# A change to a kernel

A Trainium2 kernel in raw Bass. Each change is traced through the code before it is run; then its result is given, and at the end why.

## The inputs

From the reference program:

~~~python
kernel_name = 'mk_gps_d1_gnn_r8_8de486'
~~~

The reference program's inputs, by name, type and shape:

~~~text
x: float32 [6250, 512]
src: int32 [100000]
dst: int32 [100000]
L0_gnn_self_w: float32 [512, 512]
L0_gnn_self_b: float32 [512]
L0_gnn_neigh_w: float32 [512, 512]
L0_gnn_neigh_b: float32 [512]
L0_mix_Wq: float32 [512, 512]
L0_mix_bq: float32 [512]
L0_mix_Wk: float32 [512, 512]
L0_mix_bk: float32 [512]
L0_mix_Wv: float32 [512, 512]
L0_mix_bv: float32 [512]
L0_mix_Wo: float32 [512, 512]
L0_mix_bo: float32 [512]
L0_mix_W1: float32 [512, 256]
L0_mix_b1: float32 [256]
L0_mix_W2: float32 [256, 512]
L0_mix_b2: float32 [512]
L0_mix_g1: float32 [512]
L0_mix_be1: float32 [512]
L0_mix_g2: float32 [512]
L0_mix_be2: float32 [512]
L0_ffn_Wr: float32 [512, 8]
L0_ffn_br: float32 [8]
L0_ffn_W1: float32 [8, 512, 256]
L0_ffn_b1: float32 [8, 256]
L0_ffn_W2: float32 [8, 256, 512]
L0_ffn_b2: float32 [8, 512]
~~~

## The kernel

This version passes the check below. Parts that the changes do not touch are left out, as marked.

~~~python
from contextlib import ExitStack
import concourse.bass as bass
from concourse import mybir
F32 = mybir.dt.float32
F32R = mybir.dt.float32r
I32 = mybir.dt.int32
U32 = mybir.dt.uint32
ALU = mybir.AluOpType
ACT = mybir.ActivationFunctionType
AX = mybir.AxisListType
P = 128
EPS_LN = 1e-5
EPS_FLOW = 1e-6
class Flow:
    def __init__(self, sem, n=1):
        self.sem, self.n, self.credit = sem, n, 2 * n
    def after(self, t, k=None):
        return self.n * t + self.credit + (self.n if k is None else k)
    def freed(self, t):
        return self.n * t + self.n
class Transfers:
    def __init__(self, sems, k=1, credit=1):
        self.sems, self.k = sems, k
        self.credit = 16 * k * credit
    def after(self, t, s):
        return 16 // len(self.sems) * self.k * (t - s) + 16 * self.k + self.credit
    def freed(self, t, s):
        return 16 // len(self.sems) * self.k * (t - s) + self.credit
def give_credit(eng, flows):
    for f in flows:
        for sem in (f.sems if isinstance(f, Transfers) else [f.sem]):
            if f.credit:
                eng.sem_inc(sem, f.credit)
def stages(eng, tiles, *parts, first=0, period=2, peel=0):
    low, high = min(a for a, _ in parts), max(a for a, _ in parts)
    def turn(t, phase):
        for ahead, step in parts:
            if not isinstance(t, int) or first <= t + ahead < tiles:
                step(t + ahead, (phase + ahead) % period)
# ... lines 40 to 49 left out
def gps_layer_kernel(nc, x, src, dst, self_wT, self_b, neigh_wT, neigh_b, Wq, bq, Wk, bk, Wv, bv, Wo, bo,
                     W1, b1, W2, b2, g1, be1, g2, be2, Wr, br, E1, e1b, E2, e2b, out):
    N, D = x.shape
    EDGES = src.shape[0]
    TILES = (N + P - 1) // P
    NP = TILES * P
    TAIL = N - (TILES - 1) * P
    C = D // P
    H = 8
    DH = D // H
    HID = W1.shape[1]
    HC = HID // P
# ... lines 62 to 68 stand in the diff
    HT = (N + EXPERTS * (P - 1)) // P
# ... lines 70 to 79 stand in the diff
        return TAIL if isinstance(t, int) and t == TILES - 1 else P
    def tile_rows(d, t, rows=P):
        return d[bass.ds(t * P, rows), :]
    def dram(name, shape, dt=F32):
        return nc.dram_tensor(name, shape, dt, kind="Internal").ap()
    xn_d = dram("xn_d", [NP, D])
    self_d = dram("self_d", [NP, D])
    y_d = dram("y_d", [NP, D])
    q_d = dram("q_d", [NP, D])
# ... lines 89 to 92 left out
    xm_d = dram("xm_d", [NP, D])
# ... lines 94 to 96 left out
    def sem(name):
        live.append(nc.alloc_semaphore(name=name))
        return live[-1]
# ... lines 100 to 102 left out
            def _(e):
                nc.clear_and_free_semaphores(live)
        live.clear()
    def flow(name, n=1):
        return Flow(sem(name), n)
    def transfers(name, k=1, credit=1, period=2):
        return Transfers([sem(f"{name}{s}") for s in range(period)], k, credit)
    class Scope:
        def __init__(self):
            self.stack = ExitStack()
        def sb(self, name, shape, dt=F32):
            return self.stack.enter_context(nc.sbuf_tensor(name, shape, dt))
        def ps(self, name, shape, dt=F32):
            return self.stack.enter_context(nc.psum_tensor(name, shape, dt))
        def two(self, name, shape, dt=F32):
            return [self.sb(f"{name}{s}", shape, dt) for s in range(2)]
        def close(self):
            self.stack.close()
    def split_products(eng, bank, hi, lo, whi, wlo, n):
        last = None
        for c in range(n):
            for a, b in ((hi, whi), (hi, wlo), (lo, whi)):
                last = eng.matmul(bank, a[:, c, :], b[:, c, :], start=(c == 0 and a is hi and b is whi),
# ... lines 126 to 143 left out
    def scatter_step(e, dest, places, recs, rows, columns, to, rec, first, scat, f_slot):
        def scatter(t, s):
# ... lines 146 to 157 left out
    def scatter_records(e, dest, places, recs, rows, columns, to, rec, first, turns, scat, f_slot):
        scatter = scatter_step(e, dest, places, recs, rows, columns, to, rec, columns * first, scat, f_slot)
        for t in range(min(turns, 2)):
            scatter(t, t)
        if turns > 2:
            stages(e, turns, (0, scatter), first=2)
        for t in range(max(0, turns - 2), turns):
            e.wait_ge(scat.sems[t % 2], scat.after(t, t % 2))
    with top:
        G = Scope()
        SCAT = 17
# ... lines 169 to 174 stand in the diff
        ones = G.sb("ones", [P, P])
        zeros = G.sb("zeros", [P, D])
        consts = G.sb("consts", [P, 4])
        eps_c, mhalf = consts[:, 0:1], consts[:, 1:2]
        pace = G.sb("pace", [P, 4])
        both = G.sb("both", [P, TILES, 2 * EXPERTS])
        br_rows = G.sb("br_rows", [P, EXPERTS])
        expert_of_tile = G.sb("expert_of_tile", [1, ST], I32)
        Till = Scope()
        bucket_of_tile = Till.sb("bucket_of_tile", [1, RT], I32)
        b2_rows = Till.sb("b2_rows", [P, D])
        wr_pair = Till.sb("wr_pair", [P, C, 2, EXPERTS], F32R)
        Held = Scope()
        qsum = Held.sb("qsum", [P, D])
        ksum = Held.sb("ksum", [P, D])
        block_mask = Held.sb("block_mask", [P, P])
# ... lines 191 to 193 left out
        place_i = Held.sb("place_i", [P, EJ], I32)
        records = Held.sb("records", [P, EJ, 2], I32)
        to8 = Held.two("to8", [P, SCAT], I32)
        rec8 = Held.two("rec8", [P, 2 * SCAT], I32)
        M = Scope()
        wmix_hi = M.sb("wmix_hi", [P, C, D], F32R)
        wmix_lo = M.sb("wmix_lo", [P, C, D], F32R)
        scale_all = M.sb("scale_all", [P, TILES, H])
# ... lines 202 to 206 left out
        for scope, those in ((Wn, late), (A, early)):
            for n in those:
                whi[n] = scope.sb(f"whi_{n}", [P, C, D], F32R)
            R = Scope()
# ... lines 211 to 219 left out
        S = Scope()
# ... lines 221 to 233 left out
        steps = S.two("steps", [P, EJ])
# ... lines 235 to 247 left out
        stats = S.sb("stats", [P, TILES, 6])
# ... lines 249 to 295 left out
        HALF = EJ // 2
# ... lines 297 to 320 left out
                def load_x(t, s):
                    e.wait_ge(f_xs.sem, f_xs.freed(t))
                    e.dma_start(xs[s][:, :, :], x[bass.ds(XG * P * t, XG * P), :]
                                .rearrange("(g p) d -> p g d", p=P)).then_inc(xs_in.sems[s], 16)
# ... lines 325 to 547 left out
        B = Scope()
        X = B.two("X", [P, D])
        XN = B.two("XN", [P, D])
# ... lines 551 to 555 left out
        K = B.two("K", [P, D])
        V = B.two("V", [P, D])
        PT = [B.ps(f"PT{s}", [P, C, P]) for s in range(2)]
        PB = {n: B.ps(f"PB_{n}", [P, D]) for n in early}
        x_in = transfers("x_in")
# ... lines 561 to 572 left out
        flows = [x_in, xn_out, *outs.values(), f_xn, f_pt, f_hi, f_lo, f_prod, f_pre,
                 *f_made.values(), f_acc, f_slot, scat]
# ... lines 575 to 631 left out
            def _(e):
                scatter_records(e, rec_d, place_i, records, P, SCAT, to8, rec8, SCAT_A, SCAT_B, scat, f_slot)
# ... lines 634 to 669 left out
        K = Cs.two("Kc", [P, G7, D])
        V = Cs.two("Vc", [P, G7, D])
# ... lines 672 to 685 left out
        XN = Cs.two("XNc", [P, D])
# ... lines 687 to 695 left out
        PSO = Cs.ps("PSO", [P, D])
        PKV = Cs.ps("PKV", [P, C, P])
        PW = [Cs.ps(f"PW{s}", [P, D]) for s in range(2)]
        PT = Cs.ps("PTc", [P, C, P])
# ... lines 700 to 715 left out
        f_sum = flow("f_sum", 6)
# ... lines 717 to 722 left out
        xn_in, y_out, self_out = transfers("xn_inc"), transfers("y_outc"), transfers("self_outc")
        f_pt, f_hi, f_lo = flow("f_ptc"), flow("f_hic"), flow("f_loc")
        f_np, f_sp, f_y, f_so = flow("f_npc"), flow("f_spc"), flow("f_yc"), flow("f_soc")
        flows = [f_slot, scat, q_in, k_in, f_sum, f_use, q_in3, k_in3, v_in3, f_dot, f_exp, f_mul, f_kv,
                 xn_in, y_out, self_out, f_pt, f_hi, f_lo, f_np, f_sp, f_y, f_so]
# ... lines 728 to 731 left out
        with nc.Block() as block:
# ... lines 733 to 850 left out
                def load_xn(u, b):
                    if not_last(u):
                        e.wait_ge(f_pt.sem, f_pt.freed(u))
                        e.dma_start(XN[b][:, :], tile_rows(xn_d, u)).then_inc(xn_in.sems[b], 16)
# ... lines 855 to 886 left out
            def _(e):
# ... lines 888 to 993 left out
                for c in range(C):
                    for h in range(P // DH):
                        r = slice(h * DH, (h + 1) * DH)
                        ins = e.scalar_tensor_tensor(out=kv_blocks[r, c, :], in0=PKV[r, c, :],
                                                     scalar=e_inv[r, c * (P // DH) + h:c * (P // DH) + h + 1],
                                                     in1=block_mask[r, :], op0=ALU.mult, op1=ALU.mult)
                    ins.then_inc(s_kvn, 1)
                for c in range(C):
                    e.wait_ge(s_whi, c + 1)
                    e.tensor_tensor(wmix_lo[:, c, :], PW[c % 2][:, :], wmix_hi[:, c, :].bitcast(F32),
                                    ALU.subtract).then_inc(s_wlo, 1)
# ... lines 1005 to 1036 stand in the diff
        HL = Es.sb("HL", [P, HC, P], F32R)
        stats = Es.two("stats_e", [P, 6])
        mv = Es.two("mv_e", [P, 2])
        rs = Es.two("rs_e", [P, 1])
        sc = Es.sb("sc_e", [P, 1])
        PTQ = Es.ps("PTQ", [P, C, P])
        PTU = Es.ps("PTU", [P, C, P])
        PO = Es.ps("PO", [P, D])
        PH = Es.ps("PH", [P, D])
        PHT = Es.ps("PHT", [P, C, P])
# ... lines 1047 to 1052 stand in the diff
        s_v4 = sem("s_v4")
        f_slot = flow("f_slot_e", 2)
        scat = transfers("scat_e", SCAT_E, credit=0)
        x_in, xn_in, qs_in, xm_out = transfers("x_in4"), transfers("xn_in4"), transfers("qs_in4"), transfers("xm_out")
        f_qs = flow("f_qs")
        f_tq = flow("f_tq")
        f_qh = flow("f_qh")
        f_ql = flow("f_ql")
        f_po = flow("f_po")
        f_xnb = flow("f_xnb")
        f_y = flow("f_y")
        f_st = flow("f_st")
        f_mv = flow("f_mv4")
        f_rs = flow("f_rs4", 2)
        f_u = flow("f_u")
        f_tu = flow("f_tu")
        f_uh = flow("f_uh")
        f_ul = flow("f_ul")
        f_ph = flow("f_ph")
        f_hb = flow("f_hb")
        f_hg = flow("f_hg")
        f_th = flow("f_th")
        f_hh = flow("f_hh")
        f_hl = flow("f_hl")
        f_pf = flow("f_pf")
        f_sum = flow("f_sum4")
# ... lines 1079 to 1084 stand in the diff
                give_credit(e, flows)
                e.dma_start(raw1[:, :, :], W1.rearrange("(c p) n -> p c n", p=P)).then_inc(s_in4, 16)
                e.dma_start(raw2[:, :, :], W2.rearrange("(c p) n -> p c n", p=P)).then_inc(s_in4, 16)
                e.dma_start(wr_raw[:, :, :], Wr.rearrange("(c p) n -> p c n", p=P)).then_inc(s_in4, 16)
                e.dma_start(br_raw[:, :], br.rearrange("(a n) -> a n", a=1)).then_inc(s_in4, 16)
                e.dma_start(g2col[:, :], g2).then_inc(s_in4, 16)
                e.dma_start(be2col[:, :], be2).then_inc(s_in4, 16)
                e.dma_start(b1raw[:, :], b1.rearrange("(a n) -> a n", a=1)).then_inc(s_in4, 16)
                e.dma_start(brow2[:, 0, :], bo.rearrange("(a n) -> a n", a=1)).then_inc(s_in4, 16)
                e.dma_start(brow2[:, 1, :], b2.rearrange("(a n) -> a n", a=1)).then_inc(s_in4, 16)
                def load_qs(t, s):
                    e.wait_ge(f_tq.sem, f_tq.freed(t))
                    e.dma_start(QS[s][:, :], tile_rows(q_d, t)).then_inc(qs_in.sems[s], 16)
                def load_x(t, s):
                    rows = rows_of(t)
                    e.wait_ge(f_sum.sem, f_sum.freed(t))
                    e.dma_start(X[s][0:rows, :], tile_rows(x, t, rows)).then_inc(x_in.sems[s], 16)
                def load_xn(t, s):
                    e.wait_ge(f_y.sem, f_y.freed(t))
                    e.dma_start(XN[s][:, :], tile_rows(xn_d, t)).then_inc(xn_in.sems[s], 16)
# ... lines 1105 to 1113 stand in the diff
                                       SCAT * (SCAT_A + SCAT_B + SCAT_C), scat, f_slot)
                def root(t, s):
                    e.wait_ge(f_mv.sem, f_mv.after(t))
                    e.wait_ge(f_u.sem, f_u.freed(t))
                    e.wait_ge(f_rs.sem, f_rs.after(t - 1))
# ... lines 1119 to 1129 stand in the diff
            def _(e):
                e.wait_ge(s_in4, 16 * 9)
                e.matmul(PO[:, :], ones[0:1, :], brow2[:, 0, :], start=True, stop=True)
                e.matmul(PF[:, :], ones[0:1, :], brow2[:, 1, :], start=True, stop=True)
                e.matmul(PR[:, 0:EXPERTS], ones[0:1, :], br_raw[:, :], start=True, stop=True)
                e.wait_ge(s_wide4, C)
                e.matmul(PH[:, 0:HID], ones[0:1, :], b1raw[:, :], start=True, stop=False)
                for c in range(C):
                    mm = e.matmul(PH[:, 0:HID], be2_wide[:, c, :], raw1[:, c, :], start=False, stop=(c == C - 1))
                mm.then_inc(s_mm4, 1)
                e.wait_ge(s_v4, 4)
                def turn_u(t, s):
                    e.wait_ge(f_u.sem, f_u.after(t))
                    e.wait_ge(f_ul.sem, f_ul.after(t - 1))
                    for c in range(C):
                        mm = e.transpose(PTU[:, c, :], U[:, c * P:(c + 1) * P], ident[:, :])
                    mm.then_inc(f_tu.sem, 1)
                def attention(t, s):
                    e.wait_ge(f_ql.sem, f_ql.after(t))
                    e.wait_ge(f_y.sem, f_y.after(t - 1))
                    split_products(e, PO[:, :], QH[s], QL[s], wmix_hi, wmix_lo, C).then_inc(f_po.sem, 1)
                def first_products(t, s):
                    e.wait_ge(f_ul.sem, f_ul.after(t))
                    e.wait_ge(f_hb.sem, f_hb.after(t - 1))
                    split_products(e, PH[:, 0:HID], UH[s], UL[s], w1_hi, w1_lo, C).then_inc(f_ph.sem, 1)
                def turn_q(t, s):
                    e.wait_ge(f_qs.sem, f_qs.after(t))
                    e.wait_ge(f_ql.sem, f_ql.after(t - 1))
                    for c in range(C):
                        mm = e.transpose(PTQ[:, c, :], QS[s][:, c * P:(c + 1) * P], ident[:, :])
                    mm.then_inc(f_tq.sem, 1)
                def second_products(t, s):
                    e.wait_ge(f_hl.sem, f_hl.after(t))
                    e.wait_ge(f_xm.sem, f_xm.after(t - 1))
                    split_products(e, PF[:, :], HH, HL, w2_hi, w2_lo, HC).then_inc(f_pf.sem, 1)
                def turn_hidden(t, s):
                    e.wait_ge(f_hg.sem, f_hg.after(t))
                    e.wait_ge(f_hl.sem, f_hl.after(t - 1))
# ... lines 1168 to 1177 stand in the diff
                        .then_inc(s_hi4, 1)
                e.activation(wr_pair[:, :, 0, :], wr_raw[:, :, :], ACT.Copy).then_inc(s_hi4, 1)
                for c in range(HC):
                    e.activation(w2_hi[:, c, :], raw2[:, c, :], ACT.Copy).then_inc(s_hi4, 1)
                def high_u(t, s):
                    e.wait_ge(f_tu.sem, f_tu.after(t))
                    e.wait_ge(f_ph.sem, f_ph.freed(t))
                    e.activation(UH[s][:, :, :], PTU[:, :, :], ACT.Copy).then_inc(f_uh.sem, 1)
                def gelu(t, s):
                    e.wait_ge(f_hb.sem, f_hb.after(t))
                    e.wait_ge(f_th.sem, f_th.freed(t))
                    e.activation(HG[s][:, :], HB[:, :], ACT.Gelu).then_inc(f_hg.sem, 1)
                def high_q(t, s):
                    e.wait_ge(f_tq.sem, f_tq.after(t))
                    e.wait_ge(f_po.sem, f_po.freed(t))
                    e.activation(QH[s][:, :, :], PTQ[:, :, :], ACT.Copy).then_inc(f_qh.sem, 1)
                def high_hidden(t, s):
# ... lines 1195 to 1201 stand in the diff
                for c in range(C):
                    e.tensor_scalar(be2_wide[:, c, :], ones[:, :], be2col[:, c:c + 1], None, ALU.mult)\
                        .then_inc(s_wide4, 1)
                e.wait_ge(s_hi4, C + 1 + HC)
                for c in range(C):
                    e.scalar_tensor_tensor(out=w1_lo[:, c, :], in0=raw1[:, c, :], scalar=g2col[:, c:c + 1],
                                           in1=w1_hi[:, c, :].bitcast(F32), op0=ALU.mult, op1=ALU.subtract)
                e.tensor_tensor(w2_lo[:, :, :], raw2[:, :, :], w2_hi[:, :, :].bitcast(F32), ALU.subtract)
# ... lines 1210 to 1216 left out
                def low(to, bank, hi, f_high, f_low, t):
                    e.wait_ge(f_high.sem, f_high.after(t))
                    e.tensor_tensor(to[:, :, :], bank, hi[:, :, :].bitcast(F32), ALU.subtract)\
                        .then_inc(f_low.sem, 1)
                def low_u(t, s):
                    low(UL[s], PTU[:, :, :], UH[s], f_uh, f_ul, t)
                def low_q(t, s):
                    low(QL[s], PTQ[:, :, :], QH[s], f_qh, f_ql, t)
                def low_hidden(t, s):
                    low(HL, PHT[:, 0:HC, :], HH, f_hh, f_hl, t)
                def scaled_q(t, s):
                    e.wait_ge(qs_in.sems[s], qs_in.after(t, s))
                    rows = QS[s][:, :].rearrange("p (h d) -> p h d", h=H)
                    e.tensor_tensor(rows, rows, scale_all[:, bass.ds(t, 1), :].rearrange("p t h -> p (t h)")
                                    .unsqueeze(2).broadcast_to([P, H, DH]), ALU.mult).then_inc(f_qs.sem, 1)
                def xn_with_bias(t, s):
                    e.wait_ge(xn_in.sems[s], xn_in.after(t, s))
                    e.tensor_tensor(XN[s][:, :], XN[s][:, :], bo_rows[:, :], ALU.add).then_inc(f_xnb.sem, 1)
                def y_statistics(t, s):
# ... lines 1236 to 1245 left out
                def bias(t, s):
                    e.wait_ge(f_ph.sem, f_ph.after(t))
                    e.wait_ge(f_hg.sem, f_hg.after(t - 1))
                    e.tensor_tensor(HB[:, :], PH[:, 0:HID], b1_rows[:, :], ALU.add).then_inc(f_hb.sem, 1)
                def normal(t, s):
                    e.wait_ge(f_rs.sem, f_rs.after(t))
                    e.wait_ge(f_tu.sem, f_tu.after(t - 1))
                    e.tensor_scalar(U[:, :], Y[s][:, :], mv[s][:, 0:1], rs[s][:, :], ALU.subtract, ALU.mult)\
                        .then_inc(f_u.sem, 1)
                def sum_up(t, s):
                    e.wait_ge(x_in.sems[s], x_in.after(t, s))
                    e.wait_ge(xm_out.sems[s], xm_out.freed(t, s))
                    e.tensor_tensor(XM[s][:, :], X[s][:, :], Y[s][:, :], ALU.add).then_inc(f_sum.sem, 1)
                def mixed(t, s):
# ... lines 1260 to 1285 stand in the diff
        f_pace = flow("f_pace")
        g_in = [transfers(f"g_in{j}_", credit=0) for j in range(GRP)]
# ... lines 1288 to 1302 stand in the diff
                       allow_small_or_imprecise_dtypes=True).then_inc(s_cols, 1)
                e.wait_ge(s_table, 16)
                def gather(t, s):
                    e.wait_ge(f_emm.sem, f_emm.freed(t))
                    e.wait_ge(f_from.sem, f_from.after(t))
                    e.wait_ge(f_pace.sem, f_pace.after(t - 1))
                    e.tensor_tensor(pace[:, 1:2], zeros[:, 0:1], zeros[:, 1:2], ALU.add).then_inc(f_pace.sem, 1)
                    for j in range(GRP):
# ... lines 1311 to 1317 stand in the diff
                    e.wait_ge(f_hot.sem, f_hot.after(t))
                    for j in range(GRP):
                        e.wait_ge(g_in[j].sems[s], g_in[j].after(t, s))
# ... lines 1321 to 1327 stand in the diff
                e.tensor_copy(row_f[:, :], table[:, :, 1]).then_inc(s_rowf, 1)
                e.wait_ge(s_rowf, 1)
                e.wait_ge(s_cols, 1)
                e.tensor_copy(PC[:, :], columns[:, :]).then_inc(s_rowf, 1)
                e.wait_ge(s_rowf, 2)
                def hot(t, s):
                    e.wait_ge(f_emm.sem, f_emm.freed(t))
                    e.tensor_tensor(onehot[s][:, :, :], PC[:, :].unsqueeze(1).broadcast_to([P, GRP, P]),
                                    row_f[:, bass.ds(GRP * t, GRP)].unsqueeze(2).broadcast_to([P, GRP, P]),
                                    ALU.is_equal).then_inc(f_hot.sem, 1)
# ... lines 1338 to 1354 stand in the diff
        Z = Es.two("Ze", [P, D])
        ZH = Es.two("ZHe", [P, C, P], F32R)
        ZL = Es.two("ZLe", [P, C, P], F32R)
        stats1 = Es.two("stats1", [P, 6])
        mv1 = Es.two("mv1", [P, 2])
        rs1 = Es.two("rs1", [P, 1])
        sc1 = Es.sb("sc1", [P, 1])
        nb1 = Es.two("nb1", [P, 1])
        nb0 = Es.sb("nb0", [P, 1])
        PTZ = [Es.ps(f"PTZ{s}", [P, C, P]) for s in range(2)]
        PLG = [Es.ps(f"PLG{s}", [P, D]) for s in range(2)]
# ... lines 1366 to 1377 left out
        flows = [xm_in, x1_out, z_out, f_xb, f_x1, f_st1, f_mv1, f_rs1, f_z, f_tz, f_zh, f_zl, f_lg, f_la]
        with nc.Block() as block:
            @block.sync
            def _(e):
# ... lines 1382 to 1385 left out
                def store(t, s):
                    e.wait_ge(f_x1.sem, f_x1.after(t))
                    e.dma_start(tile_rows(zx_d, t)[:, D:2 * D], agg[:, bass.ds(t * D, D)]).then_inc(x1_out.sems[s], 16)
# ... lines 1389 to 1396 left out
            def _(e):
                def bias(t, s):
                    e.wait_ge(xm_in.sems[s], xm_in.after(t, s))
                    e.tensor_tensor(XM[s][:, :], XM[s][:, :], b2_rows[:, :], ALU.add).then_inc(f_xb.sem, 1)
# ... lines 1401 to 1413 left out
            def _(e):
# ... lines 1415 to 1420 left out
                def router(t, s):
                    e.wait_ge(f_zl.sem, f_zl.after(t))
                    e.wait_ge(f_la.sem, f_la.freed(t))
                    for c in range(C):
                        for a in (ZH, ZL):
                            mm = e.matmul(PLG[s][:, 0:2 * EXPERTS], a[s][:, c, :],
# ... lines 1427 to 1448 left out
            def _(e):
                def x1_of(t, s):
                    rows = agg[:, bass.ds(t * D, D)]
# ... lines 1452 to 1454 left out
                def x1_statistics(t, s):
                    rows = agg[:, bass.ds(t * D, D)]
# ... lines 1457 to 1460 left out
                def spread(t, s):
                    e.wait_ge(f_st1.sem, f_st1.after(t))
                    e.wait_ge(f_z.sem, f_z.freed(t))
                    e.memset(pace[:, 0:1], 0.0)
                    e.bn_aggr(mv1[s][:, :], stats1[s][:, :]).then_inc(f_mv1.sem, 1)
                def low_z(t, s):
                    e.wait_ge(f_zh.sem, f_zh.after(t))
                    e.tensor_tensor(ZL[s][:, :, :], PTZ[s][:, :, :], ZH[s][:, :, :].bitcast(F32), ALU.subtract)\
                        .then_inc(f_zl.sem, 1)
# ... lines 1470 to 1475 stand in the diff
        e1_hi = W.sb("e1_hi", [P, EXPERTS, C, HID], F32R)
        e1_lo = W.sb("e1_lo", [P, EXPERTS, C, HID], F32R)
        e2_hi = W.sb("e2_hi", [P, EXPERTS, HC, D], F32R)
        e1b_rows = W.sb("e1b_rows", [P, EXPERTS, HID])
        e2b_rows = W.sb("e2b_rows", [P, EXPERTS, D])
        slot_tok = W.sb("slot_tok", [P, ST], I32)
        slot_w = W.sb("slot_w", [P, ST])
        ONCE = 7
        BATCHES = 2 * TILES // ONCE
# ... lines 1485 to 1526 left out
        PL = F2.ps("PL", [P, 2, HT, 2])
# ... lines 1528 to 1723 left out
        ROUND = 8
        from_m = F3.sb("from_m", [P, ROUND], I32)
        w_m = F3.sb("w_m", [P, ROUND])
        ZX = [F3.sb(f"ZX{s}", [P, 2 * D]) for s in range(ROUND)]
        ZH = F3.sb("ZHm", [P, 2, C, P], F32R)
        ZL = F3.sb("ZLm", [P, 2, C, P], F32R)
        HB = F3.sb("HBm", [P, 2, HID])
        HH = F3.sb("HHm", [P, 2, HC, P], F32R)
        HL = F3.sb("HLm", [P, 2, HC, P], F32R)
        PTZ = [F3.ps(f"PTZm{s}", [P, C, P]) for s in range(2)]
        PH = [F3.ps(f"PHm{s}", [P, D]) for s in range(2)]
        PHT = [F3.ps(f"PHTm{s}", [P, C, P]) for s in range(2)]
        PY = [F3.ps(f"PYm{s}", [P, D]) for s in range(2)]
# ... lines 1737 to 1741 left out
        f_from = flow("f_fromm")
# ... lines 1743 to 1746 left out
        f_hb = flow("f_hbm")
        f_hr = flow("f_hrm")
        f_th = flow("f_thm")
        f_hh = flow("f_hhm")
        f_hl = flow("f_hlm")
        f_y = flow("f_ym")
        f_yo = flow("f_yom")
        flows = [sum_out, z_in, f_ab, f_paced, f_from, f_tz, f_zh, f_zl, f_h, f_hb, f_hr, f_th, f_hh, f_hl, f_y, f_yo]
# ... lines 1755 to 1760 left out
            def _(e):
                give_credit(e, flows)
                for half in range(2):
                    e.dma_start(zx2_d[N:NP, half * D:(half + 1) * D], zeros[0:NP - N, :]).then_inc(s_none, 16)
                e.wait_ge(s_none, 32)
# ... lines 1766 to 1830 left out
                def turn_hidden(t, s):
                    e.wait_ge(f_hr.sem, f_hr.after(t))
                    e.wait_ge(f_hl.sem, f_hl.freed(t))
                    for m in range(HC):
                        mm = e.transpose(PHT[s % 2][:, m, :], HB[:, s % 2, m * P:(m + 1) * P], ident[:, :])
                    mm.then_inc(f_th.sem, 1)
# ... lines 1837 to 1882 left out
                def low_hidden(t, s):
                    e.wait_ge(f_hh.sem, f_hh.after(t))
                    e.tensor_tensor(HL[:, s % 2, :, :], PHT[s % 2][:, 0:HC, :], HH[:, s % 2, :, :].bitcast(F32),
                                    ALU.subtract).then_inc(f_hl.sem, 1)
# ... lines 1887 to 1916 left out
~~~

## The check

Each version is built for the chip and then run in the instruction-level simulator with its race detector on. The run must end, and the outputs must be finite and agree with the reference within bounds. A version can fail by a data race, a semaphore race, a deadlock, NaN or inf, wrong values, a read of memory that it has not written, or a refusal by the build. The simulator fills memory that was never written with NaN and refuses most reads of bytes that still belong to an earlier tile.

## Change 1, to the kernel above

~~~diff
--- before.py
+++ after.py
@@ -62,7 +62,7 @@
     EXPERTS = E1.shape[0]
     EJ = -(-EDGES // P)
     FILL = P * EJ - EDGES
-    GRP = 7
+    GRP = 6
     ETILES = (EDGES - TILES) // P + TILES + 1
     ETILES += -ETILES % GRP
     GROUPS = EXPERTS + 1
@@ -70,10 +70,10 @@
     HT += HT % 2
     ST = 2 * HT
     NOROW = 200
-    RT = ETILES + 1
+    RT = ETILES + 2
     PAIRS = (TILES + 1) // 2
     PACK = 4096
-    PADS = 6
+    PADS = 4
     assert RT % PADS == 0 and RT % 2 == 0
     assert 0 < FILL < EJ < PACK and FILL <= P and EJ % 2 == 0 and TILES % 2 == 1
     def rows_of(t):
@@ -169,6 +169,10 @@
         SCAT_TURNS = EJ // SCAT
         SCAT_A, SCAT_B, SCAT_C = 1, 18, 19
         SCAT_E, SCAT_LAST = 4, 34
+        FUSED = 17
+        FRONT = TILES - FUSED
+        STEPS = 8
+        assert FRONT == SCAT_LAST - 2 and FUSED * STEPS < ETILES // GRP
         assert SCAT_E * SCAT_LAST == SCAT * (SCAT_TURNS - SCAT_A - SCAT_B - SCAT_C)
         assert SCAT * SCAT_TURNS == EJ
         ident = G.sb("ident", [P, P])
@@ -1005,32 +1009,37 @@
         Cs.close()
         Wn.close()
         clear_semaphores()
+        R = Scope()
+        agg = R.sb("agg", [P, TILES * D])
+        Wm = Scope()
+        w1_hi = Wm.sb("w1_hi", [P, C, HID], F32R)
+        w1_lo = Wm.sb("w1_lo", [P, C, HID], F32R)
+        w2_hi = Wm.sb("w2_hi", [P, HC, D], F32R)
+        w2_lo = Wm.sb("w2_lo", [P, HC, D], F32R)
+        b1_rows = Wm.sb("b1_rows", [P, HID])
+        bo_rows = Wm.sb("bo_rows", [P, D])
+        Once = Scope()
+        raw1 = Once.sb("w1_raw", [P, C, HID])
+        raw2 = Once.sb("w2_raw", [P, HC, D])
+        g2col = Once.sb("g2col", [P, C])
+        be2col = Once.sb("be2col", [P, C])
+        be2_wide = Once.sb("be2_wide", [P, C, P])
+        wr_raw = Once.sb("wr_raw", [P, C, EXPERTS])
+        br_raw = Once.sb("br_raw", [1, EXPERTS])
+        b1raw = Once.sb("b1raw", [1, HID])
+        brow2 = Once.sb("brow2", [1, 2, D])
+        Once.close()
         Es = Scope()
-        w1_hi = Es.sb("w1_hi", [P, C, HID], F32R)
-        w1_lo = Es.sb("w1_lo", [P, C, HID], F32R)
-        w2_hi = Es.sb("w2_hi", [P, HC, D], F32R)
-        w2_lo = Es.sb("w2_lo", [P, HC, D], F32R)
-        b1_rows = Es.sb("b1_rows", [P, HID])
-        bo_rows = Es.sb("bo_rows", [P, D])
-        raw1 = Es.sb("w1_raw", [P, C, HID])
-        raw2 = Es.sb("w2_raw", [P, HC, D])
-        g2col = Es.sb("g2col", [P, C])
-        be2col = Es.sb("be2col", [P, C])
-        be2_wide = Es.sb("be2_wide", [P, C, P])
-        wr_raw = Es.sb("wr_raw", [P, C, EXPERTS])
-        br_raw = Es.sb("br_raw", [1, EXPERTS])
-        b1raw = Es.sb("b1raw", [1, HID])
-        brow2 = Es.sb("brow2", [1, 2, D])
+        QH = Es.two("QH", [P, C, P], F32R)
+        QL = Es.two("QL", [P, C, P], F32R)
+        UH = Es.two("UH", [P, C, P], F32R)
+        UL = Es.two("UL", [P, C, P], F32R)
         X = Es.two("Xe", [P, D])
         XN = Es.two("XNe", [P, D])
         Y = Es.two("Ye", [P, D])
         XM = Es.two("XMe", [P, D])
         QS = Es.two("QSe", [P, D])
         U = Es.sb("Ue", [P, D])
-        QH = Es.two("QH", [P, C, P], F32R)
-        QL = Es.two("QL", [P, C, P], F32R)
-        UH = Es.two("UH", [P, C, P], F32R)
-        UL = Es.two("UL", [P, C, P], F32R)
         HB = Es.sb("HB", [P, HID])
         HG = Es.two("HG", [P, HID])
         HH = Es.sb("HH", [P, HC, P], F32R)
@@ -1047,6 +1056,7 @@
         PF = Es.ps("PF", [P, D])
         PR = Es.ps("PR", [P, D])
         s_in4 = sem("s_in4")
+        s_agg = sem("s_agg")
         s_wide4 = sem("s_wide4")
         s_mm4 = sem("s_mm4")
         s_hi4 = sem("s_hi4")
@@ -1079,6 +1089,8 @@
         f_xm = flow("f_xm")
         flows = [f_slot, scat, x_in, xn_in, qs_in, xm_out, f_qs, f_tq, f_qh, f_ql, f_po, f_xnb, f_y, f_st, f_mv, f_rs, f_u,
                  f_tu, f_uh, f_ul, f_ph, f_hb, f_hg, f_th, f_hh, f_hl, f_pf, f_sum, f_xm]
+        AGG_LOADS = 7
+        assert TILES % AGG_LOADS == 0
         with nc.Block() as block:
             @block.sync
             def _(e):
@@ -1105,9 +1117,10 @@
                 def store(t, s):
                     e.wait_ge(f_xm.sem, f_xm.after(t))
                     e.dma_start(tile_rows(xm_d, t), XM[s][:, :]).then_inc(xm_out.sems[s], 16)
-                stages(e, TILES, (6, load_qs), (4, load_xn), (3, load_x), (0, store))
+                stages(e, FRONT, (6, load_qs), (4, load_xn), (3, load_x), (0, store))
                 for s in range(2):
-                    e.wait_ge(xm_out.sems[s], xm_out.after(TILES - 1 - s, (TILES - 1 - s) % 2))
+                    e.wait_ge(xm_out.sems[s], xm_out.after(FRONT - 1 - s, (FRONT - 1 - s) % 2))
+                e.wait_ge(s_agg, 16 * AGG_LOADS)
             @block.gpsimd
             def _(e):
                 scatter = scatter_step(e, rec_d, place_i, records, P, SCAT_E, to8, rec8,
@@ -1119,11 +1132,15 @@
                     e.tensor_tensor(sc[:, :], mv[s][:, 1:2], eps_c, ALU.add).then_inc(f_rs.sem, 1)
                     e.wait_ge(f_rs.sem, f_rs.after(t, 1))
                     e.tensor_tensor(rs[s][:, :], sc[:, :], mhalf, ALU.pow).then_inc(f_rs.sem, 1)
+                def root_of_front(t, s):
+                    if not isinstance(t, int) or t < FRONT:
+                        root(t, s)
+                for t in range(2):
+                    scatter(t, t)
                 for t in range(2):
                     root(t, t)
-                    scatter(t, t)
-                stages(e, SCAT_LAST, (0, root), (0, scatter), first=2)
-                stages(e, TILES, (0, root), first=SCAT_LAST)
+                    scatter(t + 2, t)
+                stages(e, SCAT_LAST, (0, scatter), (-2, root_of_front), first=4)
                 for s in range(2):
                     e.wait_ge(scat.sems[s], scat.after(SCAT_LAST - 1 - s, (SCAT_LAST - 1 - s) % 2))
             @block.tensor
@@ -1168,10 +1185,15 @@
                     for m in range(HC):
                         mm = e.transpose(PHT[:, m, :], HG[s][:, m * P:(m + 1) * P], ident[:, :])
                     mm.then_inc(f_th.sem, 1)
-                stages(e, TILES, (1, turn_u), (3, attention), (1, first_products), (4, turn_q),
+                stages(e, FRONT, (1, turn_u), (3, attention), (1, first_products), (4, turn_q),
                        (0, second_products), (1, turn_hidden))
             @block.scalar
             def _(e):
+                for i in range(AGG_LOADS):
+                    n = TILES // AGG_LOADS
+                    e.dma_start(agg[:, i * n * D:(i + 1) * n * D].rearrange("p (t d) -> p t d", d=D),
+                                self_d[i * n * P:(i + 1) * n * P, :].rearrange("(t p) d -> p t d", p=P))\
+                        .then_inc(s_agg, 16)
                 e.wait_ge(s_in4, 16 * 9)
                 for c in range(C):
                     e.activation(w1_hi[:, c, :], raw1[:, c, :], ACT.Copy, scale=g2col[:, c:c + 1])\
@@ -1195,7 +1217,7 @@
                     e.wait_ge(f_th.sem, f_th.after(t))
                     e.wait_ge(f_pf.sem, f_pf.after(t - 1))
                     e.activation(HH[:, :, :], PHT[:, 0:HC, :], ACT.Copy).then_inc(f_hh.sem, 1)
-                stages(e, TILES, (1, high_u), (1, gelu), (4, high_q), (1, high_hidden))
+                stages(e, FRONT, (1, high_u), (1, gelu), (4, high_q), (1, high_hidden))
             @block.vector
             def _(e):
                 e.wait_ge(s_in4, 16 * 9)
@@ -1260,26 +1282,36 @@
                     e.wait_ge(f_pf.sem, f_pf.after(t))
                     e.wait_ge(f_sum.sem, f_sum.after(t))
                     e.tensor_tensor(XM[s][:, :], PF[:, :], XM[s][:, :], ALU.add).then_inc(f_xm.sem, 1)
-                stages(e, TILES, (1, low_u), (1, sum_up), (3, xn_with_bias), (3, y_statistics), (1, bias), (5, scaled_q),
+                stages(e, FRONT, (1, low_u), (1, sum_up), (3, xn_with_bias), (3, y_statistics), (1, bias), (5, scaled_q),
                        (2, normal), (4, low_q), (0, mixed), (1, low_hidden))
         Es.close()
-        M.close()
-        Held.close()
         clear_semaphores()
-        R = Scope()
-        agg = R.sb("agg", [P, TILES * D])
         Ds = Scope()
         turns = ETILES // GRP
         table = Ds.sb("table", [P, ETILES, 2], I32)
         row_f = Ds.sb("row_f", [P, ETILES])
-        columns = Ds.sb("columns", [P, P])
         from8 = Ds.two("from8", [P, GRP], I32)
         gathered = [[Ds.sb(f"gathered{s}_{j}", [P, D]) for j in range(GRP)] for s in range(2)]
         onehot = Ds.two("onehot", [P, GRP, P])
+        AH = Ds.sb("AH", [P, C, P], F32R)
+        AL = Ds.sb("AL", [P, C, P], F32R)
+        HH = Ds.sb("HHf", [P, HC, P], F32R)
+        HL = Ds.sb("HLf", [P, HC, P], F32R)
+        stats = Ds.sb("stats_f", [P, 6])
+        mv = Ds.sb("mv_f", [P, 2])
+        rs = Ds.sb("rs_f", [P, 1])
+        sc = Ds.sb("sc_f", [P, 1])
+        Y, U = qsum, ksum
+        columns = block_mask
+        QS = place_i[:, 0:D].bitcast(F32)
+        HB = place_i[:, D:D + HID].bitcast(F32)
+        old = records[:, :, :].rearrange("p j w -> p (j w)")
+        X, XN, XM = (old[:, i * D:(i + 1) * D].bitcast(F32) for i in range(3))
         PA = [Ds.ps(f"PA{j}", [P, D]) for j in range(GRP)]
         PC = Ds.ps("PC", [P, P])
+        PM = Ds.ps("PM", [P, D])
+        PMT = PM[:, :].rearrange("p (c n) -> p c n", n=P)
         s_table = sem("s_table")
-        s_agg = sem("s_agg")
         s_cols = sem("s_cols")
         s_rowf = sem("s_rowf")
         f_from = flow("f_from")
@@ -1288,15 +1320,51 @@
         f_hot = flow("f_hot")
         f_emm = flow("f_emm", GRP)
         f_add = flow("f_add", GRP)
-        flows = [f_from, f_pace, *g_in, f_hot, f_emm, f_add]
+        x_in, xn_in = transfers("x_in5", period=1), transfers("xn_in5", period=1)
+        qs_in, xm_out = transfers("qs_in5", period=1), transfers("xm_out5", period=1)
+        f_qs, f_tq, f_qh, f_ql, f_po = flow("f_qs5"), flow("f_tq5"), flow("f_qh5"), flow("f_ql5"), flow("f_po5")
+        f_xnb, f_y, f_st, f_mv, f_rs = flow("f_xnb5"), flow("f_y5"), flow("f_st5"), flow("f_mv5"), flow("f_rs5", 2)
+        f_u, f_tu, f_uh, f_ul, f_ph = flow("f_u5"), flow("f_tu5"), flow("f_uh5"), flow("f_ul5"), flow("f_ph5")
+        f_hb, f_hg, f_th, f_hh, f_hl = flow("f_hb5"), flow("f_hg5"), flow("f_th5"), flow("f_hh5"), flow("f_hl5")
+        f_pf, f_sum, f_xm = flow("f_pf5"), flow("f_sum5"), flow("f_xm5")
+        flows = [f_from, f_pace, *g_in, f_hot, f_emm, f_add, x_in, xn_in, qs_in, xm_out, f_qs, f_tq, f_qh, f_ql, f_po,
+                 f_xnb, f_y, f_st, f_mv, f_rs, f_u, f_tu, f_uh, f_ul, f_ph, f_hb, f_hg, f_th, f_hh, f_hl, f_pf, f_sum,
+                 f_xm]
+        def woven(e, tile):
+            with e.Fori(0, FUSED - 1, 1) as m:
+                tile(m)
+            tile(FUSED - 1)
         with nc.Block() as block:
             @block.sync
             def _(e):
                 give_credit(e, flows)
                 e.dma_start(table[:, :, :], rec_d.rearrange("(p t) w -> p t w", p=P)[:, 0:ETILES, :])\
                     .then_inc(s_table, 16)
-                e.dma_start(agg[:, :].rearrange("p (t d) -> p t d", d=D),
-                            self_d.rearrange("(t p) d -> p t d", p=P)).then_inc(s_agg, 16)
+                def load_qs(m):
+                    e.dma_start(QS, tile_rows(q_d, m + FRONT)).then_inc(qs_in.sems[0], 16)
+                def load_xn(m):
+                    e.dma_start(XN, tile_rows(xn_d, m + FRONT)).then_inc(xn_in.sems[0], 16)
+                def load_x(m, rows=P):
+                    e.dma_start(X[0:rows, :], tile_rows(x, m + FRONT, rows)).then_inc(x_in.sems[0], 16)
+                def store(m):
+                    e.wait_ge(f_xm.sem, f_xm.after(m))
+                    e.dma_start(tile_rows(xm_d, m + FRONT), XM).then_inc(xm_out.sems[0], 16)
+                def tile(m, rows=P):
+                    e.wait_ge(f_tq.sem, f_tq.after(m))
+                    load_qs(m + 1)
+                    e.wait_ge(f_y.sem, f_y.after(m))
+                    load_xn(m + 1)
+                    e.wait_ge(f_sum.sem, f_sum.after(m))
+                    load_x(m + 1, rows)
+                    store(m)
+                load_qs(0)
+                load_xn(0)
+                load_x(0)
+                with e.Fori(0, FUSED - 2, 1) as m:
+                    tile(m)
+                tile(FUSED - 2, TAIL)
+                store(FUSED - 1)
+                e.wait_ge(xm_out.sems[0], xm_out.after(FUSED - 1, 0))
             @block.gpsimd
             def _(e):
                 e.iota(columns[:, :], pattern=[[1, P]], base=0, channel_multiplier=0,
@@ -1311,7 +1379,21 @@
                         e.indirect_dma_start(gathered[s][j][:, :], None, y_d,
                                              bass.IndirectOffsetOnAxis(from8[s][:, j:j + 1], 0))\
                             .then_inc(g_in[j].sems[s], 16)
-                stages(e, turns, (0, gather))
+                def root(m):
+                    e.wait_ge(f_mv.sem, f_mv.after(m))
+                    e.wait_ge(f_u.sem, f_u.after(m - 1))
+                    e.wait_ge(f_rs.sem, f_rs.after(m - 1))
+                    e.tensor_tensor(sc[:, :], mv[:, 1:2], eps_c, ALU.add).then_inc(f_rs.sem, 1)
+                    e.wait_ge(f_rs.sem, f_rs.after(m, 1))
+                    e.tensor_tensor(rs[:, :], sc[:, :], mhalf, ALU.pow).then_inc(f_rs.sem, 1)
+                def tile(m):
+                    for k in range(STEPS):
+                        if k == 4:
+                            root(m)
+                        gather(m * STEPS + k, k % 2)
+                woven(e, tile)
+                for t in range(FUSED * STEPS, turns):
+                    gather(t, t % 2)
             @block.tensor
             def _(e):
                 def spread(t, s):
@@ -1321,7 +1403,55 @@
                         e.wait_ge(f_add.sem, f_add.after(t - 1, j + 1))
                         e.matmul(PA[j][:, :], onehot[s][:, j, :], gathered[s][j][:, :], start=True, stop=True)\
                             .then_inc(f_emm.sem, 1)
-                stages(e, turns, (0, spread))
+                def turn_q(m):
+                    e.wait_ge(f_qs.sem, f_qs.after(m))
+                    e.wait_ge(f_xm.sem, f_xm.after(m - 1))
+                    for c in range(C):
+                        mm = e.transpose(PMT[:, c, :], QS[:, c * P:(c + 1) * P], ident[:, :])
+                    mm.then_inc(f_tq.sem, 1)
+                def attention(m):
+                    e.wait_ge(f_ql.sem, f_ql.after(m))
+                    split_products(e, PM[:, :], AH, AL, wmix_hi, wmix_lo, C).then_inc(f_po.sem, 1)
+                def turn_u(m):
+                    e.wait_ge(f_u.sem, f_u.after(m))
+                    for c in range(C):
+                        mm = e.transpose(PMT[:, c, :], U[:, c * P:(c + 1) * P], ident[:, :])
+                    mm.then_inc(f_tu.sem, 1)
+                def first_products(m):
+                    e.wait_ge(f_ul.sem, f_ul.after(m))
+                    split_products(e, PM[:, 0:HID], AH, AL, w1_hi, w1_lo, C).then_inc(f_ph.sem, 1)
+                def turn_hidden(m):
+                    e.wait_ge(f_hg.sem, f_hg.after(m))
+                    for c in range(HC):
+                        mm = e.transpose(PMT[:, c, :], HB[:, c * P:(c + 1) * P], ident[:, :])
+                    mm.then_inc(f_th.sem, 1)
+                def second_products(m):
+                    e.wait_ge(f_hl.sem, f_hl.after(m))
+                    split_products(e, PM[:, :], HH, HL, w2_hi, w2_lo, HC).then_inc(f_pf.sem, 1)
+                def tile(m):
+                    steps = (turn_q, attention, None, None, turn_u, first_products, turn_hidden, second_products)
+                    for k in range(STEPS):
+                        spread(m * STEPS + k, k % 2)
+                        if steps[k]:
+                            steps[k](m)
+                woven(e, tile)
+                for t in range(FUSED * STEPS, turns):
+                    spread(t, t % 2)
+            @block.scalar
+            def _(e):
+                def tile(m):
+                    e.wait_ge(f_tq.sem, f_tq.after(m))
+                    e.wait_ge(f_ph.sem, f_ph.after(m - 1))
+                    e.activation(AH[:, :, :], PMT[:, :, :], ACT.Copy).then_inc(f_qh.sem, 1)
+                    e.wait_ge(f_tu.sem, f_tu.after(m))
+                    e.wait_ge(f_po.sem, f_po.after(m))
+                    e.activation(AH[:, :, :], PMT[:, :, :], ACT.Copy).then_inc(f_uh.sem, 1)
+                    e.wait_ge(f_hb.sem, f_hb.after(m))
+                    e.activation(HB, HB, ACT.Gelu).then_inc(f_hg.sem, 1)
+                    e.wait_ge(f_th.sem, f_th.after(m))
+                    e.wait_ge(f_pf.sem, f_pf.after(m - 1))
+                    e.activation(HH[:, :, :], PMT[:, 0:HC, :], ACT.Copy).then_inc(f_hh.sem, 1)
+                woven(e, tile)
             @block.vector
             def _(e):
                 e.wait_ge(s_table, 16)
@@ -1338,17 +1468,102 @@
                 def indices(t, s):
                     e.wait_ge(f_emm.sem, f_emm.freed(t))
                     e.tensor_copy(from8[s][:, :], table[:, bass.ds(GRP * t, GRP), 0]).then_inc(f_from.sem, 1)
-                def add(t, s):
-                    e.wait_ge(s_agg, 16)
+                def add(t, j):
+                    b = e.value_load(bucket_of_tile[0:1, bass.ds(GRP * t + j, 1)], min_val=0, max_val=TILES - 1)
+                    rows = agg[:, bass.ds(b * D, D)]
+                    e.wait_ge(f_add.sem, f_add.after(t, j) if j else f_add.after(t - 1))
+                    e.wait_ge(f_emm.sem, f_emm.after(t, j + 1))
+                    e.tensor_tensor(rows, rows, PA[j][:, :], ALU.add).then_inc(f_add.sem, 1)
+                def scaled_q(m):
+                    e.wait_ge(qs_in.sems[0], qs_in.after(m, 0))
+                    rows = QS.rearrange("p (h d) -> p h d", h=H)
+                    e.tensor_tensor(rows, rows, scale_all[:, bass.ds(m + FRONT, 1), :].rearrange("p t h -> p (t h)")
+                                    .unsqueeze(2).broadcast_to([P, H, DH]), ALU.mult).then_inc(f_qs.sem, 1)
+                def xn_with_bias(m):
+                    e.wait_ge(xn_in.sems[0], xn_in.after(m, 0))
+                    e.tensor_tensor(XN, XN, bo_rows[:, :], ALU.add).then_inc(f_xnb.sem, 1)
+                def low(to, bank, hi, f_high, f_low, m):
+                    e.wait_ge(f_high.sem, f_high.after(m))
+                    e.tensor_tensor(to[:, :, :], bank, hi[:, :, :].bitcast(F32), ALU.subtract)\
+                        .then_inc(f_low.sem, 1)
+                def low_q(m):
+                    e.wait_ge(f_ph.sem, f_ph.after(m - 1))
+                    low(AL, PMT[:, :, :], AH, f_qh, f_ql, m)
+                def low_u(m):
+                    e.wait_ge(f_po.sem, f_po.after(m))
+                    low(AL, PMT[:, :, :], AH, f_uh, f_ul, m)
+                def low_hidden(m):
+                    e.wait_ge(f_pf.sem, f_pf.after(m - 1))
+                    low(HL, PMT[:, 0:HC, :], HH, f_hh, f_hl, m)
+                def y_of(m):
+                    e.wait_ge(f_po.sem, f_po.after(m))
+                    e.wait_ge(f_xnb.sem, f_xnb.after(m))
+                    e.wait_ge(f_sum.sem, f_sum.after(m - 1))
+                    e.wait_ge(f_u.sem, f_u.after(m - 1))
+                    e.tensor_tensor(Y[:, :], PM[:, :], XN, ALU.add).then_inc(f_y.sem, 1)
+                def y_statistics(m):
+                    e.wait_ge(f_y.sem, f_y.after(m))
+                    e.bn_stats(stats[:, :], Y[:, :]).then_inc(f_st.sem, 1)
+                    e.wait_ge(f_st.sem, f_st.after(m))
+                    e.memset(pace[:, 0:1], 0.0)
+                    e.bn_aggr(mv[:, :], stats[:, :]).then_inc(f_mv.sem, 1)
+                def sum_up(m):
+                    e.wait_ge(x_in.sems[0], x_in.after(m, 0))
+                    e.wait_ge(f_y.sem, f_y.after(m))
+                    e.wait_ge(xm_out.sems[0], xm_out.freed(m, 0))
+                    e.tensor_tensor(XM, X, Y[:, :], ALU.add).then_inc(f_sum.sem, 1)
+                def normal(m):
+                    e.wait_ge(f_rs.sem, f_rs.after(m))
+                    e.wait_ge(f_tu.sem, f_tu.after(m - 1))
+                    e.tensor_scalar(U[:, :], Y[:, :], mv[:, 0:1], rs[:, :], ALU.subtract, ALU.mult)\
+                        .then_inc(f_u.sem, 1)
+                def bias(m):
+                    e.wait_ge(f_ph.sem, f_ph.after(m))
+                    e.wait_ge(f_th.sem, f_th.after(m - 1))
+                    e.tensor_tensor(HB, PM[:, 0:HID], b1_rows[:, :], ALU.add).then_inc(f_hb.sem, 1)
+                def mixed(m):
+                    e.wait_ge(f_pf.sem, f_pf.after(m))
+                    e.wait_ge(f_sum.sem, f_sum.after(m))
+                    e.tensor_tensor(XM, PM[:, :], XM, ALU.add).then_inc(f_xm.sem, 1)
+                def turn(t, s, after_two=None, after_four=None, ahead=True):
+                    if ahead:
+                        hot(t + 1, 1 - s)
                     for j in range(GRP):
-                        b = e.value_load(bucket_of_tile[0:1, bass.ds(GRP * t + j, 1)], min_val=0,
-                                         max_val=TILES - 1)
-                        rows = agg[:, bass.ds(b * D, D)]
-                        e.wait_ge(f_add.sem, f_add.after(t, j) if j else f_add.after(t - 1))
-                        e.wait_ge(f_emm.sem, f_emm.after(t, j + 1))
-                        e.tensor_tensor(rows, rows, PA[j][:, :], ALU.add).then_inc(f_add.sem, 1)
-                stages(e, turns, (1, hot), (0, add), (2, indices))
+                        add(t, j)
+                        if j == 1 and after_two:
+                            after_two()
+                        if j == 3 and after_four:
+                            after_four()
+                    if ahead and not (isinstance(t, int) and t + 2 >= turns):
+                        indices(t + 2, s)
+                def first_half(m):
+                    turn(m * STEPS + 1, 1, lambda: low_q(m))
+                    turn(m * STEPS + 2, 0, lambda: y_of(m), lambda: y_statistics(m))
+                    turn(m * STEPS + 3, 1, lambda: sum_up(m))
+                    turn(m * STEPS + 4, 0, lambda: normal(m))
+                    turn(m * STEPS + 5, 1, lambda: low_u(m))
+                def tile(m):
+                    first_half(m)
+                    turn(m * STEPS + 6, 0, lambda: bias(m), lambda: scaled_q(m + 1))
+                    turn(m * STEPS + 7, 1, lambda: low_hidden(m), lambda: xn_with_bias(m + 1))
+                    turn(m * STEPS + 8, 0, lambda: mixed(m))
+                indices(0, 0)
+                indices(1, 1)
+                hot(0, 0)
+                scaled_q(0)
+                xn_with_bias(0)
+                turn(0, 0)
+                with e.Fori(0, FUSED - 1, 1) as m:
+                    tile(m)
+                last = FUSED - 1
+                first_half(last)
+                turn(last * STEPS + 6, 0, lambda: bias(last))
+                turn(last * STEPS + 7, 1, lambda: low_hidden(last))
+                turn(last * STEPS + 8, 0, lambda: mixed(last))
+                for t in range(last * STEPS + 9, turns):
+                    turn(t, t % 2, ahead=t + 1 < turns)
         Ds.close()
+        Wm.close()
         clear_semaphores()
         Es = Scope()
         XM = Es.two("XMp", [P, D])
@@ -1470,6 +1685,8 @@
                 stages(e, TILES, (4, x1_of), (3, spread), (4, x1_statistics), (0, low_z))
         Es.close()
         R.close()
+        M.close()
+        Held.close()
         Till.close()
         clear_semaphores()
         W = Scope()
~~~

### Trace

1. Hunks in order.
- `GRP` 7→6, `RT` = `ETILES + 2`, `PADS` 4; new `FUSED`, `FRONT`, `STEPS` with asserts.
- `agg` and the mixing weights move to `R` and `Wm`; raw weights go to `Once`, closed before `Es`, so `Es` reuses their bytes; QH, QL, UH, UL come first.
- `s_agg` moves to that block, with seven ACT loads of `agg` and a sync wait.
- That block now runs `FRONT` tiles; Pool runs scatter ahead of root with a `-2` part.
- The gather block gains 17 fused tiles: PM, AH, AL, HH, HL, buffers aliased onto `Held`, about 27 new semaphores, rewritten turns.
- `Wm`, `M` and `Held` close later.

2. Constants. `SCAT_E * SCAT_LAST` = 136 = 17·8, so `SCAT_TURNS` = 46 and EJ = 782. The assert gives FRONT = 32, so TILES = 49. EDGES lies between 782·128−128 and 782·128. With EDGES 100000, ETILES = 780+50 = 830, rounded to 834; turns = 139; RT = 836, divisible by 4 and 2. The old values 833 and 834 % 6 = 0 agree with the passing code. 17·8 = 136 < 139 holds, and 49 % 7 = 0. The padding code using `PADS` is left out.

3. Shapes and space. The inputs give D = 512, and H = 8, so DH = 64; the head slices `h * DH` start at partitions 0 and 64. The bank slices `PH[:, 0:HID]` of a [P, D] tensor require HID ≤ D; L0_mix_W1 is [512, 256], so HID = 256. `place_i` holds 782 words against D+HID = 768; `records` holds 1564 against 3D = 1536. PSUM: 6 PA + PC + PM = 8 tensors, the same count as 7 + 1 before. `agg` is 98 KiB, and with weights, table and gathered tiles the block comes close to the limit of about 208 KiB. Closes are LIFO: Ds, Wm, later R, M, Held, Till.

4. Does `Es` overwrite raw weights still in use? At HID = 256, Once takes about 4+4+2+1+4 KiB plus small columns, under the 16 KiB of QH, QL, UH, UL; the early DMA targets X, XN, QS then lie above it. The first write there is `high_q`, which waits `f_tq.after(0)`. `turn_q` on PE stands after the setup matmuls and waits `f_qs`, issued by DVE after its setup reads. ACT's own raw reads precede it, and DVE waits for them (`s_hi4`) before it issues `f_qs`. TensorE's matmuls complete in program order per the Trainium skill (TensorE page). QL follows `f_qh`. It closes at these sizes.

5. `agg` loads: `self_d` comes from an earlier block. All seven DMAs share `s_agg`, but the only wait is for the full 112, so partial counts cannot mislead. Removing `e.wait_ge(s_agg, 16)` from `add` is covered by sync's wait before the earlier block ends.

6. End of the front block: s=0 waits `sems[0]` for `after(31, 1)` = 8·30+32 = 272. Slot 0 received stores 0,2..30, so 16·16+16 = 272. s=1 waits `after(30, 0)` = 272 on the odd slot, also 16 stores. The crossed index is harmless.

7. Pool schedule. Scatters 0..3 and roots 0, 1 are explicit. `stages(e, SCAT_LAST, (0, scatter), (-2, root_of_front), first=4)` must supply roots 2..31. For an integer t the printed filter `first <= t + ahead` would drop root 2 at t=4 and root 3 at t=5. For a loop variable the filter is skipped. If the loop starts at t=4, roots 2..31 run (t=33 gives 31), and the epilogue's 32 and 33 are dropped by `t < FRONT`. If it starts at `first - low` = 6, roots 2 and 3 vanish and `normal(2)` waits for ever. The lines choosing the start are left out, so this stays an open risk. The `root_of_front` guard and the equality in the assert fit the first reading.

8. Credits for one-slot flows: `after(-1)` equals the credit 2n, so first trips pass. For `period=1`, `after(m, 0)` = 16m+32 and `freed(m, 0)` = 16m+16, meaning stores 0..m−1 have landed. Each next load is issued after the consumer of the previous load, so no two share a semaphore in flight.

9. Gather pipeline, first trips: indices 0 and 1, hot 0, then `turn(0, 0)` issues hot 1, adds 0, indices 2. Middle m=5: DVE turns 41..48; gather and spread 40..47. Last: DVE m=16 covers 129..136, then 137 and 138; PE and Pool finish 136..138. `hot(t+1)` stops at 138 and indices at 138. Parity of `8m+k` matches the slots. hot(t+1) needs `f_emm` 6t+12, reached when spread t−1 is complete.

10. Deadlock between engines? PE order: spread 8m, turn_q, spread 8m+1, attention, ..., spread 8m+4, turn_u, first_products after 8m+5, turn_hidden after 8m+6, second_products after 8m+7. DVE `low_q` sits in turn 8m+1, after ACT's copy of turn_q; attention waits it. `y_of` in turn 8m+2 follows attention. Pool's root precedes gather 8m+4 and waits `f_mv` from turn 8m+2, whose adds need only gathers through 8m+2. `normal` in 8m+4 follows it, and turn_u waits for that. `mixed(m)` sits in 8m+8, after second_products; the next turn_q waits `f_xm` but stands after spread 8(m+1), so the turn's adds can reach it. Sync's order f_tq, f_y, f_sum, f_xm matches DVE's order. No cycle appears.

11. Sharing PM: the chain is PE→ACT→DVE→PE at each transpose, and PE→DVE→PE after attention and first_products. turn_u's `f_u` is later than `y_of`'s read; turn_hidden's `f_hg` follows `bias`. Thus two engines never meet in PM's bank. spread writes PA[j] only after `f_add.after(t - 1, j + 1)`.

12. Reuse of SBUF. AH for q waits `f_ph.after(m - 1)`, for u `f_po.after(m)`; DVE reads precede those. AL waits likewise. HH and HL wait `f_pf`, HB waits `f_th`, U waits `f_tu`, Y waits `f_sum` and `f_u`, mv is protected by `f_u`, XM by `xm_out.freed`. Gelu in place waits `f_hb`. Scatter has ended before `place_i` and `records` are reused.

13. Tail: sync's `tile(15, TAIL)` loads tile 48 with TAIL rows; later rows keep tile 47's finite data. Every aliased buffer is written before it is read: QS, XN and X by the three initial loads, `columns` by iota, and Y, U, HB and XM by DVE's `y_of`, `normal`, `bias` and `sum_up`. GpSimd touches only SBUF; each DVE op takes at most one tensor from PSUM.

14. Weighing: the riskiest new access is PM passing among three engines, closed on PE's side by `f_xm`, `f_ql`, `f_u`, `f_ul`, `f_hg` and `f_hl` waits. One doubt remains: the hidden loop start for the `-2` part (a hang if it starts at 6). No printed line shows a certain fault, so the forecast is a pass with deadlock as the main alternative.

Verdict before the run: it passes the check (chance of passing: 66 in 100).

### Result

The version deadlocked.

~~~text
DeadlockException: Deadlock detected!
simulate(): machine quiescent with 5 timeline(s) still parked — deadlock:
  Core 0: DVE waits for PL, PL waits for DVE.
  The program has branches, so an instruction said to be still to come may never run.
  Core 0: DVE is stuck at I-6196 (EventSemaphore, just before kernel.py:1275): f_rs4 (Sem126) is 8 and must be >= 10. PL I-5376 (TensorTensor, kernel.py:1132) would add 1, but comes 2 instructions after I-5367, where PL is stuck; 7 more instructions would add to it.
  Core 0: PL is stuck at I-5367 (RegisterAlu, just before kernel.py:1132): f_mv4 (Sem125) is 6 and must be >= 7. DVE I-6171 (BNStatsAggregate, kernel.py:1267) adds 1 on each pass of its loop, and DVE is stuck in that loop at I-6196; 4 more instructions would add to it.
  Core 0: PE is stuck at I-5657 (EventSemaphore, just before kernel.py:1162): f_u (Sem127) is 4 and must be >= 5. DVE I-6197 (TensorScalarPtr, kernel.py:1275) would add 1, but comes 1 instruction after I-6196, where DVE is stuck; 5 more instructions would add to it.
  Core 0: ACT is stuck at I-5969 (RegisterAlu, just before kernel.py:1207): f_tu (Sem128) is 4 and must be >= 5. PE I-5601 (Matmult, kernel.py:1162) adds 1 on each pass of its loop, and PE is stuck in that loop at I-5657; 6 more instructions would add to it.
  Core 0: SP is stuck at I-17524 (FusedRegOps, just before kernel.py:1119): f_xm (Sem139) is 2 and must be >= 3. DVE I-6204 (TensorTensor, kernel.py:1284) would add 1, but comes 5 instructions after I-6196, where DVE is stuck; 7 more instructions would add to it.
~~~

## Trying a fix

Step 7's second reading fits: `f_rs4` at 8 is credit 4 plus roots 0 and 1, while `normal(2)` needs 10. Pool waits at `f_mv4` >= 7, which is `root(4)`. `first=4` drops roots 2 and 3, so both must be issued explicitly before `stages`.

~~~diff
--- before.py
+++ after.py
@@ -1141,4 +1141,6 @@
                     root(t, t)
                     scatter(t + 2, t)
+                for t in range(2, 4):
+                    root(t, t % 2)
                 stages(e, SCAT_LAST, (0, scatter), (-2, root_of_front), first=4)
                 for s in range(2):
~~~

Roots 0 to 3 are now explicit and the loop supplies 4 to 31, so `f_rs` can reach every count that `normal` awaits. Root 3 needs `f_mv` 6, which the message shows reached, and `f_u` 4, given after root 1. No root waits on a scatter, so the order adds no cycle. The remaining risk is the fused gather block, which has not yet run: its shared `PM` bank and aliased buffers may hide a second fault. Chance of passing: 77 in 100.

The patched version passed the check.

The pass confirms that roots 2 and 3 were the missing ones, and the fused gather block now ran clean; the patched version was not run on a chip. The patch cures the fault and keeps the change, but runs roots 2 and 3 ahead of scatters 4 and 5. "both must be issued explicitly" is too strong: a call whose bound admits root 2 would do. No other printed `stages` call has a negative offset.

## Why change 1 failed

In `stages`, `first <= t + ahead < tiles` bounds each part's own tile, not the turn, so one `first` starts every part at the same tile. The old code gave root and scatter the same offset, 0, with `first=2`, so one bound suited both.

The program itself lacks the increments, so a chip would hang too (not run): the Trainium skill's page on hangs lists an unsatisfiable set of semaphore waits as a cause.

The trace in hindsight. Step 7 reached the fault and let it go. It wrote that if the loop starts at 6, "roots 2 and 3 vanish and `normal(2)` waits for ever", then preferred a loop starting at t=4, because `root_of_front` and the equality in the assert were said to fit that reading.

The guard points the other way. With turns 4 to 33 the offset of −2 gives roots 2 to 31, and `t < FRONT` would not be needed. It is needed if the turns run on to 34 and 35, that is, if the range is widened per part through `low` and `high`. Step 7 itself counted such an epilogue. The equality in the assert decides nothing: in both readings turn 33 gives root 31, the last tile of the front block. Under that reading the steady loop most likely starts later too (its lines are left out), and turns 4 and 5 are whole numbers, at which the filter applies.

Step 14 then called this a doubt and forecast a pass. Step 10's finding of no cycle concerned the gather block, where no deadlock was reported and which the patched version ran through.

To carry over. When a part of a software pipeline gets a new offset beside hand-run first turns, list the tiles that each part covers, by hand and in the loop. Check whether the start bound applies to the turn or to the part's own tile.
